# A change to a kernel

A Trainium2 kernel in raw Bass. Each change is traced through the code before it is run; then its result is given, and at the end why.

## The inputs

From the reference program:

~~~python
kernel_name = 'mk_gnn_resnorm_d4_gnn_r16_3f6014'
~~~

The reference program's inputs, by name, type and shape:

~~~text
x: float32 [1875, 256]
src: int32 [60000]
dst: int32 [60000]
edge_type_2: int32 [60000]
edge_type_8: int32 [60000]
L0_gnn_conv_weights: float32 [8, 4, 256, 64]
L0_gnn_attn_l: float32 [8, 4, 64]
L0_gnn_attn_r: float32 [8, 4, 64]
L0_gnn_h_bias: float32 [256]
L1_gnn_W_rel: float32 [2, 256, 256]
L1_gnn_b_rel: float32 [2, 256]
L1_gnn_W_ih: float32 [1024, 256]
L1_gnn_b_ih: float32 [1024]
L1_gnn_b_hh: float32 [1024]
L1_gnn_W1: float32 [128, 256]
L1_gnn_b1: float32 [128]
L1_gnn_W2: float32 [128, 128]
L1_gnn_b2: float32 [128]
L1_gnn_W3: float32 [256, 128]
L1_gnn_b3: float32 [256]
L2_gnn_W_proj1: float32 [256, 256]
L2_gnn_b_proj1: float32 [256]
L2_gnn_W_l1: float32 [256, 256]
L2_gnn_b_l1: float32 [256]
L2_gnn_W_r1: float32 [256, 256]
L2_gnn_W_proj2: float32 [256, 256]
L2_gnn_b_proj2: float32 [256]
L2_gnn_W_l2: float32 [256, 256]
L2_gnn_b_l2: float32 [256]
L2_gnn_W_r2: float32 [256, 256]
L3_gnn_weight: float32 [256, 256]
L3_gnn_attn_l: float32 [4, 64]
L3_gnn_attn_r: float32 [4, 64]
~~~

## The kernel

This version passes the check below. Parts that the changes do not touch are left out, as marked.

~~~python
import concourse.bass as bass
from concourse import mybir
from contextlib import ExitStack
F32 = mybir.dt.float32
F16 = mybir.dt.float16
BF16 = mybir.dt.bfloat16
I32 = mybir.dt.int32
SP, DVE, PE = mybir.EngineType.SP, mybir.EngineType.DVE, mybir.EngineType.PE
U16 = mybir.dt.uint16
ALU = mybir.AluOpType
ACT = mybir.ActivationFunctionType
AX = mybir.AxisListType
N = 1875
E = 60000
D = 256
P = 128
NT = -(-N // P)
NP = NT * P
NLAST = N - (NT - 1) * P
H = 4
HD = D // H
R8 = 8
R2 = 2
GR = 4
EP = GR * P * P
TILES = -(-E // P)
WIN = 16
WINS = -(-N // WIN)
NW = WINS * WIN
STEPS = E // P + WINS
SH = NT
KW = WIN * SH
PAD_DST = 2047
BIG = 1e30
EPS = 1e-5
Q = 4 * P
FW = D + H
PG = 4
NG = P // PG
OPG = PG // 2 + 1
AU = 32
AS = 8
A_N = (STEPS - AS) // AU
TABS_AT = 10
NFS = 8
SC = -(-STEPS // P)
SFULL = SC - 1
GTAIL = -(-(STEPS - SFULL * P) // PG)
KOW = PG * SC * P
assert SFULL * P <= 512 and PG * P <= 512 and PG * SC * 3 * H <= 512
GB = 7
NGB = TILES // GB
assert NGB * GB == TILES and NGB % 2 == 1
BATCH = 16 * GB
NSLOT = 3
GC_ER, GC_ET, GC_LOOP = 10, 2, 62
LINE = 4
RSTEPS = E // P + NT
RB = 4
RK, PACK = 4, 4096
OPACK = 2 ** 15
assert STEPS % 2 == 0 and AU % 2 == 0 and KW * WINS < OPACK
RBLK = -(-TILES // RB)
RRING = 32
NRB = RRING // RB
RG = 8
RGRP = -(-RSTEPS // RG)
RB8 = 8
ORING = 3
assert NT <= RRING - RB and RRING % RB == 0 and RG == 2 * RB
GROUPS = [(t, min(t + 4, NT)) for t in range(0, NT, 4)]
CW = NW // 4
CN = 3 * P
NC = NP // CN
STRIDE = -(-STEPS // LINE) * LINE
A_SLO, A_KEY, A_DJ, A_IDX, A_WS, A_WI, A_IOT = (STRIDE * i for i in range(7))
A_SEL = 7 * STRIDE
A_F = A_SEL + GR * STEPS
A_SUM = A_F + 4 * Q
A_DG = A_SUM + H * STEPS
A_BIG = A_DG + Q
A_W0 = A_BIG
A_XT0 = A_W0 + 2 * R8 * D
A_FS = A_XT0 + 2 * NP
A_IE = A_DG
A_RING = A_BIG
A_KO = A_RING + 2 * GB * FW
A_OHT = A_KO + 2048
A_ERW = A_OHT + 2048
A_ERS = A_ERW + WINS * 3 * H // 2
A_OH = A_OHT
A_SK = A_OH + AS * (P // 2 + KW)
A_EV = A_ERS
A_ET = A_KO
A_SELT = A_ET + 2 * 4 * P
A_S = A_RING + 4096
A_BA = A_S + H * Q
A_FA = A_ERS
A_CIN, A_CRF, A_CRB = A_SLO, A_WS, A_WS + Q
A_FL = A_DJ
A_NF, A_NL, A_NB = A_SEL + GB * FW, A_F, A_ERS + P * SC * H
assert A_S >= A_RING + 2 * GB * FW
G_EARLY = GR - 1
B_EARLY = -(-G_EARLY * P // GB)
A_OR = 2 * NP
A_TB = A_F + Q
A_DJR = A_F + 3 * Q
A_AL = A_SUM
A_HB = A_AL + H * Q
assert A_SK + 2 * AU <= A_ERS and GB * FW <= GR * STEPS
assert A_TB % LINE == 0 and A_OR + ORING * RG * P <= A_TB and RSTEPS <= Q
A_X = 0
A_XT = A_X + 2 * NP
A_B1 = A_XT + 2 * NP
A_B2 = A_B1 + NT * (D + 2 * H)
A_CH = A_B2 + 2 * NP
A_WT = A_CH + 2 * NW
A_REM = A_WT + 12 * D
A_BI = A_REM + D
A_END = A_BI + 4 * D
MW = 3 * D // 2
A_CNT = A_B1 + NT * MW
A_FB = A_WT - RRING * FW
assert A_FB >= A_HB + D and A_OR >= A_X + NT * D
assert A_CNT + NW <= A_CH and A_B1 + R2 * NT * MW <= A_WT and A_B1 + 12 * CN <= A_CNT
SPAN = (2048 + 1 - (P - 1)) // P - 1
assert A_FS + NFS * 2 * FW <= A_END and A_BA + H * Q <= A_FA and A_FA + H * Q <= A_NB and A_NB + Q <= A_END and A_NF + Q <= A_NL and A_CRB + Q <= A_X + (NT - 1) * D and A_CIN + 2 * Q <= A_FL and A_FL + 2 * Q <= A_WS and A_ERS + P * SC * H <= A_END and A_KO + 3 * KOW // 2 <= A_ERW
def build(nc, rec, x, xT, edge0, w0, a0l, a0r, cols, hrow, wrel, brow, wih, w1, w2, w3, b3, wp1, bp1, wl1, bl1, wr1, wp2, bp2, wl2, bl2, wr2,
          wt3, a3l, a3r, out):
    ctx = ExitStack()
    with ctx:
        sb = lambda n, s, d: ctx.enter_context(nc.sbuf_tensor(n, s, d))
        sem = lambda n: ctx.enter_context(nc.semaphore(n))
        feat_t = nc.dram_tensor("feat_table", (NP * R8, FW), F32).ap()
        rows_t = nc.dram_tensor("edge_rows", (P, TILES * FW), F32).ap()
        er_t = nc.dram_tensor("er_table", (NP * R8, H), F32).ap()
        xt_t = nc.dram_tensor("xt_table", (NP, D + 2 * H), F32).ap()
        sorted_t = nc.dram_tensor("sorted_records", (EP, 4), I32).ap()
        al_t = nc.dram_tensor("al_table", (NP, H), F32).ap()
        AR = sb("arena", [P, A_END], F32)
        ADJ = sb("adjacency", [P, R2, NW * SH], U16)
# ... lines 142 to 151 left out
        GI = sb("gather_idx", [P, 2, GB], I32)
        TCOL = sb("step_tile", [P, SC], F32)
        BC = sb("bias_cols", [P, 32], F32)
        ST = sb("ln_stats", [P, NT, 6], F32)
        MV = sb("ln_mean_var", [P, NT, 2], F32)
        RS = sb("ln_rstd", [P, NT], F32)
        RC = sb("recip_count", [P, NT], F32)
# ... lines 159 to 161 left out
        SCOL = sb("step_times_128", [P, SC], F32)
        NXT = sb("next_tile", [P, GR, 4], I32)
        FLG = sb("unsorted_flag", [P, 1], I32)
        FLF = sb("unsorted_count", [P, 3], F32)
        RD = sb("lane_ends", [P, 2, GR * H], F32)
        BANKS = ctx.enter_context(nc.psum_tensor("bank", [P, 8 * 512], F32))
        PS = [BANKS[:, 512 * i:512 * (i + 1)] for i in range(8)]
        def ar(off, *dims, dt=None):
            n = 1
            for d in dims:
                n *= d
            v = AR[:, off:off + n]
            if len(dims) == 2:
                v = v.rearrange("p (a b) -> p a b", b=dims[1])
            elif len(dims) == 3:
                v = v.rearrange("p (a b c) -> p a b c", b=dims[1], c=dims[2])
            return v
        EARLY = ADJ[:, :, :].rearrange("p r k -> p (r k)").bitcast(F32)
        RL = EARLY[:, 0:4 * Q].bitcast(I32)
        RLv = RL.rearrange("p (n f) -> p n f", f=4)
        LI = EARLY[:, 4 * Q:5 * Q].bitcast(I32)
        LJ = EARLY[:, 5 * Q:6 * Q].bitcast(I32)
        IDm = EARLY[:, 7 * Q:8 * Q]
        AT = EARLY[:, 8 * Q:8 * Q + 4 * Q * 2].rearrange("p (a n) -> p a n", a=2)
        TMP = EARLY[:, 16 * Q:20 * Q]
        VL = EARLY[:, 20 * Q:20 * Q + 128].rearrange("p (k n) -> p k n", k=2)
        ELS = EARLY[:, 21 * Q:21 * Q + NT * 64].rearrange("p (t n) -> p t n", n=64)
        SB0 = 24 * Q
        DT = EARLY[:, SB0:SB0 + Q]
        DLO, DHI = EARLY[:, SB0 + Q:SB0 + 2 * Q], EARLY[:, SB0 + 2 * Q:SB0 + 3 * Q]
        RT = EARLY[:, SB0 + 3 * Q:SB0 + 7 * Q].bitcast(I32)
        LD = EARLY[:, SB0 + 7 * Q:SB0 + 8 * Q]
# ... lines 194 to 196 left out
        CUR = EARLY[:, SB0 + 10 * Q + 16:SB0 + 10 * Q + 32]
        TOT = EARLY[:, SB0 + 10 * Q + 32:SB0 + 10 * Q + 48]
        RNK = EARLY[:, SB0 + 10 * Q + 48:SB0 + 10 * Q + 52]
        POS = EARLY[:, SB0 + 10 * Q + 52:SB0 + 10 * Q + 53].bitcast(I32)
        RS4 = EARLY[:, SB0 + 10 * Q + 56:SB0 + 10 * Q + 60].bitcast(I32)
        NTL = GR * P
        CMR = EARLY[:, SB0:SB0 + Q].bitcast(F16)[:, 0:RSTEPS]
        WSR = EARLY[:, SB0 + Q:SB0 + Q + RSTEPS]
        IDR = EARLY[:, SB0 + 2 * Q:SB0 + 2 * Q + RSTEPS]
        IDI = EARLY[:, SB0 + 3 * Q:SB0 + 3 * Q + RSTEPS].bitcast(I32)
        SELR = EARLY[:, 53 * Q:53 * Q + GR * RSTEPS // 2].bitcast(F16).rearrange("p (g s) -> p g s", g=GR)
        SEL16 = EARLY[:, 50 * Q:50 * Q + GR * STEPS // 2].bitcast(F16).rearrange("p (g s) -> p g s", g=GR)
        FL16 = EARLY[:, SB0 + 4 * Q:SB0 + 4 * Q + 3 * Q // 2].bitcast(F16).rearrange("p (f n) -> p f n", f=3)
        SLO, KEY, DJ, IDX, WS, IOT = (ar(o, STEPS) for o in (A_SLO, A_KEY, A_DJ, A_IDX, A_WS, A_IOT))
        OFF = ar(A_WI, STEPS // 2).bitcast(I32)
        WSI = ar(A_WS, STEPS).bitcast(I32)
        WSI2 = WSI.rearrange("p (n k) -> p n k", k=2)
        SEL = ar(A_SEL, GR, STEPS)
        Fl = ar(A_F, 4, Q)
        DST = Fl[:, 2, :].rearrange("p (g e) -> p g e", g=GR)
        SUM = ar(A_SUM, Q, H)
        AL = ar(A_AL, Q, H)
        DJR = ar(A_DJR, RSTEPS)
        RTAB = ar(A_TB, RSTEPS).bitcast(I32)
        HB = ar(A_HB, D)
        OHR = ar(A_OR, ORING, RG * P)
        DG = EARLY[:, 43 * Q:44 * Q]
        LKEY = EARLY[:, 44 * Q:44 * Q + GR * (P + 1)].rearrange("p (g e) -> p g e", g=GR)
        KEY16 = EARLY[:, 47 * Q:47 * Q + SC * P // 2].bitcast(F16).rearrange("p (c e) -> p c e", e=P)
        OFFP = EARLY[:, 45 * Q + 8:45 * Q + 8 + P * SC].bitcast(I32)
        ERF = EARLY[:, 48 * Q:48 * Q + WINS * H].rearrange("p (w h) -> p w h", h=H)
        ERG = EARLY[:, 49 * Q:49 * Q + WINS * H].rearrange("p (w h) -> p w h", h=H)
        OHS = [AR[:, A_OH + k * (P // 2 + KW):A_OH + k * (P // 2 + KW) + P // 2].bitcast(F16) for k in range(AS)]
        OHK = [AR[:, A_OH + k * (P // 2 + KW) + P // 2:A_OH + (k + 1) * (P // 2 + KW)].bitcast(F16) for k in range(AS)]
        EV = [AR[:, A_EV + k * KW:A_EV + (k + 1) * KW].bitcast(U16).rearrange("p (r k) -> p r k", r=R2) for k in range(AS)]
        W0 = ar(A_W0, 2, R8 * D)
        XT0 = ar(A_XT0, 2, NP)
        FS = ar(A_FS, NFS, 2 * FW).rearrange("p k (r d) -> p k r d", d=FW)
        IE = ar(A_IE, Q).bitcast(I32)
        SLOT = [ar(o, GB, FW) for o in (A_RING, A_RING + GB * FW, A_SEL)]
        KO = [AR[:, A_KO + k * KOW // 2:A_KO + (k + 1) * KOW // 2].bitcast(F16) for k in range(3)]
        ERW = AR[:, A_ERW:A_ERS].bitcast(BF16)
        ERWv = ERW.rearrange("p (w q h) -> p w q h", q=3, h=H)
        ERS, ERSf = AR[:, A_ERS:A_ERS + P * SC * H].rearrange("p (a c h) -> p a c h", c=SC, h=H), ar(A_ERS, P * SC * H)
        ET, SELT = ar(A_ET, 2, 4 * P), ar(A_SELT, 2, 4 * P)
        S, FA, BA = ar(A_S, H, Q), ar(A_FA, H, Q), ar(A_BA, H, Q)
        FL = ar(A_FL, 2, Q)
        NF, NL, NB, CRF, CRB = (ar(o, Q)[0:H, :] for o in (A_NF, A_NL, A_NB, A_CRF, A_CRB))
        CIF, CIB = (ar(A_CIN + Q * j, Q)[0:H, :] for j in range(2))
        UNR = EARLY[0:H, 43 * Q:44 * Q]
        FB, FBf = ar(A_FB, RRING, FW), ar(A_FB, RRING * FW)
        SK = ar(A_SK, 2, AU)
        SLO_KEY = ar(A_SLO, 2, STRIDE)
        X, XT = ar(A_X, NT, D), ar(A_XT, 2, NP)
        B1, B2 = ar(A_B1, NT, D), ar(A_B2, NT, D)
        MT = [AR[:, A_B1 + MW * i:A_B1 + MW * (i + 1)] for i in range(R2 * NT)]
        CNTS = ar(A_CNT, NW)
        def parts(i):
            return [MT[i].bitcast(BF16)[:, D * q:D * (q + 1)] for q in range(3)]
        WIDE = [AR[:, A_B1 + D * i:A_B1 + D * (i + 1)] for i in range(R2 * NT)]
        def chunk(at, k, wide):
            if wide:
                return AR[:, at[1] + k * NW:at[1] + (k + 1) * NW]
            return AR[:, at[0] + k * NW // 2:at[0] + (k + 1) * NW // 2].bitcast(F16)
        REM = ar(A_REM, D)
        CH1, CH2 = (A_XT + 2 * NP - NW, A_B1 + R2 * NT * D), (A_CH, A_CH)
        CNTX = ar(A_XT, NW)
# ... lines 264 to 268 left out
        CH = ar(A_CH, 2, NW)
        HC = [ar(A_WT + 1024 + k * 2 * CN, 2, CN) for k in range(2)]
        WREL = ar(A_WT, 2 * R2, D).rearrange("p (k r) n -> p k r n", k=2)
        WIH = ar(A_WT + 1024, 2, 3 * D)
# ... lines 273 to 277 left out
        BROW = ar(A_BI, 4 * D)
        BPF = AR[:, A_BI:A_BI + 2 * D].bitcast(BF16)
        BP = BPF.rearrange("p (b n) -> p b n", n=D)
        BHI, BMID, BLO = (AR[:, A_CH + 2 * D * j:A_CH + 2 * D * (j + 1)].bitcast(BF16) for j in range(3))
        BREM = ar(A_CH + 6 * D, 4 * D)
        GT = ar(A_B1, 6, CN)
        CC, HN, X1, X2 = ar(A_B1 + 6 * CN, 2, CN), ar(A_B1 + 8 * CN, 2, CN), ar(A_B1 + 10 * CN, CN), ar(A_B1 + 11 * CN, CN)
        names = """bias_ready turn_cols kb_mm ld_rec ld_w0 ld_xt ld_at ld_e3 consts fields idx_mm idx_ev vl_done tab_mm tab_ev tab_st feat_mm
            feat_ev diag_done bc_mm sel_free collected cmp_done ws_mm selr_ready djr_mm sel_ready fld_mm fld_ev steps_done a_oh a_mm a_ev a_add
            pool_link lane_mm lane_ev flags_in flags_mm tail_ready tail_mm cin_ready cin_mm exp_ready exp_done
            alpha_ready als_mm als_ev r_oh r_wgt r_mm ld_hb ld_x ld_bc ld_wt1 ht_ready ht_add
            var_ready std_ready ln_done xt_mm xt_eva xt_evd h_mm h_ev m_mm m_ev chunk_ready chunk_used agg_eva
# ... lines 290 to 295 left out
        g_done = [sem(f"scores_gathered{i}") for i in range(NSLOT)]
        row_dma = [sem(f"row_buffer_moved{i}") for i in range(NRB)]
        fs_all = [16 * len(range(k, 4 * NT, NFS)) for k in range(NFS)]
        g3 = [sem(f"rows_gathered{i}") for i in range(len(GROUPS))]
        r_st = [sem(f"rows_stored{i}") for i in range(NSLOT)]
        REL = S3.rearrange("p a b -> p (a b)")[0:1, 0:RBLK - NRB].bitcast(I32)
        def offsets(engine, step, n, most, table=OFF):
            return nc.values_load_multi_w_load_instructions(
                table[0:1, bass.ds(step, n)],
                engines=[engine], min_val=0, max_val=most,
                skip_runtime_bounds_check_because="window and tile numbers of the walk stay in range for any sorted edges")[1]
        def kc_total(n):
            return PG // 2 * n + min(n, GTAIL)
        block = ctx.enter_context(nc.Block())
        @block.sync
        def _(sp):
            sp.dma_start(RL.rearrange("p (g n) -> p g n", g=GR),
# ... lines 313 to 327 left out
            def store_scores():
                sp.wait_ge(s["tab_ev"], 2)
                sp.dma_start(er_t.rearrange("(t p r) h -> p t (r h)", p=P, r=R8), ELS[:, :, 32:64]).then_inc(s["er_st"], 16)
            for i in range(NT * 4):
                if i == 0:
                    store_scores()
                sp.wait_ge(s["feat_ev"], i + 1)
                sp.wait_ge(s["tab_st"], i + 1)
                c, k = i % 4, i % NFS
                sp.dma_start(ftr[i // 4, :, 2 * c:2 * c + 2, :], FS[:, k, :, :]).then_inc(row_dma[k], 16)
            rows_b = rows_t.rearrange("p (t d) -> p t d", d=FW)
            for b in range(NGB):
                k = b % NSLOT
                sp.wait_ge(g_done[k], BATCH * (b // NSLOT + 1))
                sp.dma_start(rows_b[:, GB * b:GB * (b + 1), :], SLOT[k]).then_inc(r_st[k], 16)
            for k in range(NSLOT):
                sp.wait_ge(r_st[k], 16 * ((NGB + NSLOT - 1 - k) // NSLOT))
            sp.dma_start(HB[0:1, :], hrow).then_inc(s["ld_hb"], 16)
            def first_weights():
                for r in range(R2):
                    sp.dma_start(WREL[:, :, r, :], wrel[r, :, :].rearrange("(k p) n -> p k n", k=2)).then_inc(s["ld_wt1"], 16)
                for i, b in enumerate((brow[0:1, :], brow[1:2, :], b3)):
                    sp.dma_start(BROW[0:3, D * i:D * (i + 1)], b.broadcast_to([3, D])).then_inc(s["ld_wt1"], 16)
            def load_x():
                sp.wait_ge(s["a_add"], STEPS + 1)
                sp.wait_ge(s["ht_ready"], 1)
                sp.dma_start(X[:, 0:NT - 1, :], x[0:(NT - 1) * P, :].rearrange("(t p) d -> p t d", p=P)).then_inc(s["ld_x"], 16)
                sp.dma_start(X[0:NLAST, NT - 1, :], x[(NT - 1) * P:N, :]).then_inc(s["ld_x"], 16)
            for b in range(RBLK):
                t0, t1 = RB * b, min(RB * (b + 1), TILES)
                if b == 0:
                    sp.wait_ge(s["collected"], NGB)
                if b == (A_S - A_FB) // (RB * FW):
                    sp.wait_ge(s["als_mm"], H)
                if b >= NRB:
# ... lines 363 to 400 left out
        def _(pool):
            g = nc.gpsimd
            g.memset(ident[:, :], 0.0).then_inc(s["pool_link"], 1)
            g.memset(ones[:, :], 1.0)
            g.memset(ones16[:, :], 1.0)
            pool.wait_ge(s["pool_link"], 1)
            g.affine_select(out=ident[:, :], in_=ident[:, :], compare_op=ALU.not_equal, fill=1.0, base=0,
                            pattern=[[-1, P]], channel_multiplier=1)
            g.memset(ident16[:, :], 0.0).then_inc(s["pool_link"], 1)
            pool.wait_ge(s["pool_link"], 2)
            g.affine_select(out=ident16[:, :], in_=ident16[:, :], compare_op=ALU.not_equal, fill=1.0, base=0,
                            pattern=[[-1, P]], channel_multiplier=1)
            g.iota(iota128[:, :], pattern=[[1, P]], base=0, channel_multiplier=0, allow_small_or_imprecise_dtypes=True)
            g.iota(iota480[:, :], pattern=[[1, R2 * KW]], base=0, channel_multiplier=0, allow_small_or_imprecise_dtypes=True)
            g.iota(iota16[:, :], pattern=[[1, WIN]], base=0, channel_multiplier=0, allow_small_or_imprecise_dtypes=True)
            g.iota(IOT, pattern=[[1, STEPS]], base=0, channel_multiplier=0, allow_small_or_imprecise_dtypes=True)
            g.iota(pcol[:, :], pattern=[[P, GR]], base=0, channel_multiplier=1, allow_small_or_imprecise_dtypes=True)
            g.iota(w16col[:, :], pattern=[[0, 1]], base=0, channel_multiplier=WIN, allow_small_or_imprecise_dtypes=True)\
             .then_inc(s["consts"], 1)
            pool.wait_ge(s["flag_ready"], 1)
            unsorted = pool.value_load(FLG[0:1, 0:1], min_val=0, max_val=EP)
            with pool.If(unsorted >= 1):
                g.memset(TRI, 1.0).then_inc(s["srt_t"], 1)
                g.memset(TRIT, 1.0).then_inc(s["srt_t"], 1)
                pool.wait_ge(s["srt_t"], 2)
                g.affine_select(out=TRI, in_=TRI, compare_op=ALU.is_gt, fill=0.0, base=0,
                                pattern=[[-1, P]], channel_multiplier=1)
                g.affine_select(out=TRIT, in_=TRIT, compare_op=ALU.is_gt, fill=0.0, base=0,
                                pattern=[[1, P]], channel_multiplier=-1).then_inc(s["srt_tv"], 1)
                with pool.Fori(0, NTL) as i:
                    pool.wait_ge(s["srt_e"], i + 1)
                    pool.sem_inc(s["pool_gate"], 1)
                    g.indirect_dma_start(out=sorted_t, out_offset=bass.IndirectOffsetOnAxis(ap=POS, axis=0),
                                         in_=RS4, in_offset=None).then_inc(s["srt_put"], 16)
                pool.wait_ge(s["srt_put"], 16 * NTL)
                pool.dma_start(RL.rearrange("p (g n) -> p g n", g=GR),
                               sorted_t.rearrange("(g t e) f -> t g (e f)", g=GR, t=P)).then_inc(s["ld_sorted"], 16)
            pool.wait_ge(s["er_st"], 16)
            pool.dma_start(ERF, er_t[0:NW * R8, :].rearrange("(w c) h -> c w h", c=P)).then_inc(s["er_ld"], 16)
            g.memset(SUM[:, TILES:Q, :], 0.0).then_inc(s["pool_link"], 1)
            pool.wait_ge(s["idx_ev"], 1)
            for k in range(NFS):
                pool.wait_ge(row_dma[k], fs_all[k])
            pool.wait_ge(s["sel_free"], 1)
            for b in range(NGB):
                k = b % NSLOT
                if b >= NSLOT:
                    pool.wait_ge(r_st[k], 16 * (b // NSLOT))
                    pool.wait_ge(s["collected"], b - NSLOT + 1)
                for j in range(GB):
                    g.indirect_dma_start(out=SLOT[k][:, j, :], out_offset=None, in_=feat_t,
                                         in_offset=bass.IndirectOffsetOnAxis(ap=IE[:, GB * b + j:GB * b + j + 1], axis=0))\
                     .then_inc(g_done[k], 16)
            pool.wait_ge(s["ld_e3"], 16)
            pool.wait_ge(s["t_st"], 32 * len(GROUPS))
            for t in range(NT):
                g.indirect_dma_start(out=AG3[:, t, :], out_offset=None, in_=al_t,
                                     in_offset=bass.IndirectOffsetOnAxis(ap=E3[:, 0, t:t + 1], axis=0)).then_inc(g3[t // 4], 16)
                g.indirect_dma_start(out=G3[:, t, :], out_offset=None, in_=xt_t,
                                     in_offset=bass.IndirectOffsetOnAxis(ap=E3[:, 1, t:t + 1], axis=0)).then_inc(g3[t // 4], 16)
        @block.scalar
        def _(act):
            a = nc.scalar
            def row_scores(i):
                c, k = i % 4, i % NFS
                a.activation(FS[:, k, :, D:FW], ELS[:, i // 4, 8 * c:8 * c + 8].rearrange("p (r h) -> p r h", h=H), ACT.Copy).then_inc(s["tab_st"], 1)
            for i in range(NT * 4):
                if i == NFS:
# ... lines 469 to 472 left out
                if i >= NFS:
                    act.wait_ge(row_dma[i % NFS], 16 * (i // NFS))
                a.activation(FS[:, i % NFS, :, 0:D], PS[i % 4][:, :].rearrange("p (r d) -> p r d", d=D), ACT.Copy).then_inc(s["feat_ev"], 1)
                if i >= NFS:
                    row_scores(i)
            def collect(b):
                act.wait_ge(g_done[b % NSLOT], BATCH * (b // NSLOT + 1))
                a.activation(SUM[:, GB * b:GB * (b + 1), :], SLOT[b % NSLOT][:, :, D:FW], ACT.Copy).then_inc(s["collected"], 1)
            ZN = NW * SH * R2 // 2
            Z0 = 44 * Q
            ZW = Z0 // NG
            def zero(lo, hi):
                return a.activation(EARLY[:, lo:hi], ones[:, 0:1].to_broadcast([P, hi - lo]), ACT.Copy, scale=0.0)
# ... lines 486 to 490 left out
            for g in range(NG):
                if g >= 3:
                    act.wait_ge(s["er_mm"], g - 2)
                for j in range(PG // 2, PG):
                    act.wait_ge(s["kb_mm"], PG * g + j + 1)
                    a.activation(KO[g % 3][:, 512 * j:512 * j + SFULL * P], PS[j][:, 0:SFULL * P], ACT.Copy).then_inc(s["kc_ev"], 1)
                if g < GTAIL:
                    a.activation(KO[g % 3][:, PG * 512:PG * 512 + PG * P], PS[6 + g % 2][:, 0:PG * P], ACT.Copy)\
                     .then_inc(s["kc_ev"], 1)
                zero(ZW * g, ZW * (g + 1))
                if g % 3 == 0 and g:
                    collect(g // 3 - 1)
            act.wait_ge(s["er_mm"], NG)
            for c in range(SC):
                act.wait_ge(s["et_mm"], c + 1)
                if c >= 2:
                    act.wait_ge(s["sc_mm"], c - 1)
                n = min(P, STEPS - P * c)
                a.activation(ET[0:n, c % 2, :], PS[4 + c % 2][0:n, :], ACT.Copy).then_inc(s["et_ev"], 1)
                z = Z0 + (ZN - Z0) // SC * c
                cleared = zero(z, z + (ZN - Z0) // SC if c < SC - 1 else ZN)
                if c % 2:
                    collect(GC_ER + c // 2)
            cleared.then_inc(s["a_add"], 1)
            def a_evac(i, st):
                act.wait_ge(s["a_mm"], i * AU + (st + 1))
                a.activation(EV[st % AS].rearrange("p r k -> p (r k)"), PS[4 + st % 4][:, 0:R2 * KW], ACT.Copy)\
                 .then_inc(s["a_ev"], 1)
            for st in range(AS):
                a_evac(0, st)
            got = GC_ER + GC_ET
            for n in range(A_N):
                for u in range(AU):
                    a_evac(n, AS + u)
                    due = GC_ER + GC_ET + (GC_LOOP - GC_ER - GC_ET) * (AU * n + u + 1) // (A_N * AU)
                    while got < due:
                        collect(got)
                        got += 1
            for st in range(AS + A_N * AU, STEPS):
                a_evac(0, st)
            for b in range(got, B_EARLY):
                collect(b)
            for g in range(GR):
                if g == G_EARLY:
                    for b in range(max(got, B_EARLY), NGB):
                        collect(b)
                act.wait_ge(s["lane_mm"], g + 1)
                a.activation(S[:, :, P * g:P * (g + 1)], PS[g][:, :].rearrange("p (h e) -> p h e", h=H), ACT.Copy)\
                 .then_inc(s["lane_ev"], 1)
# ... lines 540 to 542 left out
            for h in range(H):
                act.wait_ge(s["als_mm"], h + 1)
                a.activation(AL[:, :, h], PS[h][:, :], ACT.Copy).then_inc(s["als_ev"], 1)
            def ln_sqrt(n):
                act.wait_ge(s["var_ready"], n)
                a.activation(RS[:, :], MV[:, :, 1], ACT.Sqrt).then_inc(s["std_ready"], 1)
            def xt_evac(n):
                for q in range(4):
                    act.wait_ge(s["xt_mm"], 8 * n + 2 * q + 1)
                    w = min(512, NP - 512 * q)
                    a.activation(XT[:, 0, 512 * q:512 * q + w], PS[2 * q][:, 0:w], ACT.Copy).then_inc(s["xt_eva"], 1)
            ln_sqrt(1)
            xt_evac(0)
            act.wait_ge(s["ld_bc"], 16)
            def message(n, bank, wide):
                dst = WIDE[n % (R2 * NT)] if wide else parts(n % (R2 * NT))[0]
                a.activation(dst, PS[bank][:, 0:D], ACT.Relu).then_inc(s["hi_ready"], 1)
            def messages1(wide):
# ... lines 561 to 574 left out
                for c in range(R2 * SH):
# ... lines 576 to 578 left out
                    a.activation(chunk(CH1, c % 2, wide), ADJ[:, r, :].rearrange("p (n s) -> p n s", s=SH)[:, :, sh],
                                 ACT.Copy).then_inc(s["chunk_ready"], 1)
            act.wait_ge(s["flag_ready"], 2)
            large = act.value_load(FLG[0:1, 0:1], min_val=0, max_val=P)
# ... lines 583 to 586 left out
            def agg_evac(dst, total):
                act.wait_ge(s["chunk_used"], total)
                for j in range(4):
                    a.activation(dst[:, 1, CW * j:CW * (j + 1)], PS[4 + j][:, 0:CW], ACT.Copy).then_inc(s["agg_eva"], 1)
            agg_evac(XT, R2 * SH)
            funcs = (ACT.Sigmoid, ACT.Sigmoid, ACT.Tanh, ACT.Tanh, ACT.Sigmoid, ACT.Sigmoid)
# ... lines 593 to 606 left out
            for v in range(2):
                def messages2(wide):
                    def cast(c):
                        if c >= 2:
                            act.wait_ge(s["chunk_used"], (R2 + v) * SH + c - 1)
                        a.activation(chunk(CH2, c % 2, wide), ADJ[:, 0, :].rearrange("p (n s) -> p n s", s=SH)[:, :, c],
                                     ACT.Copy).then_inc(s["chunk_ready"], 1)
                    for t in range(NT):
                        act.wait_ge(s["p_mm"], NT * v + t + 1)
# ... lines 616 to 631 left out
            for t in range(NT):
                act.wait_ge(s["t_mm"], t + 1)
                a.activation(XT3[:, t, :], PS[t % 4][:, 0:D + 2 * H], ACT.Copy).then_inc(s["t_ev"], 1)
            for q, (t0, t1) in enumerate(GROUPS):
                act.wait_ge(s["s3_ready"], q + 1)
# ... lines 637 to 640 left out
        def _(dve):
            v = nc.vector
            chain = [0]
            def link(ins):
                chain[0] += 1
                ins.then_inc(s["dve_link"], 1)
                dve.wait_ge(s["dve_link"], chain[0])
            LDv = LD.rearrange("p (g e) -> p g e", g=GR)
            LIf = EARLY[:, 7 * Q:8 * Q].rearrange("p (g e) -> p g e", g=GR)
            def sort_records():
                n = [0]
                def slink(ins):
                    n[0] += 1
                    ins.then_inc(s["srt_link"], 1)
                    dve.wait_ge(s["srt_link"], n[0])
# ... lines 656 to 681 left out
                K = 3
# ... lines 683 to 757 left out
            CMP = TMP[:, 0:STEPS // 2 + 1].bitcast(F16)[:, 0:STEPS]
            v.tensor_scalar(CMP, IOT, cnt[:, 1:2], None, ALU.is_ge).then_inc(s["cmp_done"], 1)
# ... lines 760 to 772 left out
            v.tensor_copy(FL16.rearrange("p f n -> p (f n)"), Fl[:, 0:3, :].rearrange("p f n -> p (f n)")).then_inc(s["sel_ready"], 1)
            dve.wait_ge(s["fld_mm"], 1)
            v.tensor_copy(SLO[:, 0:512], PS[4][:, :])
            v.tensor_copy(SLO[:, 512:STEPS], PS[5][:, 0:STEPS - 512]).then_inc(s["fld_ev"], 1)
# ... lines 777 to 796 left out
            v.scalar_tensor_tensor(RTAB, IDI, float(FW * PACK), WSR, ALU.mult, ALU.add).then_inc(s["steps_done"], 1)
# ... lines 798 to 810 left out
            v.scalar_tensor_tensor(DJR, WSR, -float(P) / D, PS[4][:, 0:RSTEPS], ALU.mult, ALU.add).then_inc(s["sel_free"], 1)
# ... lines 812 to 835 left out
            def rest_of_links(k):
                if k == 0:
                    v.memset(NB[:, Q - 1:Q], 0.0)
                    link(v.tensor_tensor(NB[:, 0:Q - 1], UNR[:, 0:Q - 1], NL[:, 1:Q], ALU.mult))
                else:
                    row = (NB, NL)[k - 1]
                    link(v.tensor_scalar(row, row, -1.0, BIG, ALU.add, ALU.mult))
# ... lines 843 to 851 left out
            def compare(g):
                for j in range(PG // 2):
                    dve.wait_ge(s["kb_mm"], PG * g + j + 1)
                    v.tensor_scalar(KO[g % 3][:, 512 * j:512 * j + SFULL * P], PS[j][:, 0:SFULL * P], pcol[:, 0:1], None, ALU.is_equal)\
                     .then_inc(s["oht"], 1)
                dve.wait_ge(s["kc_ev"], kc_total(g + 1))
                half = KO[g % 3][:, PG // 2 * 512:KOW if g < GTAIL else PG * SFULL * P]
                v.tensor_scalar(half, half, pcol[:, 0:1], None, ALU.is_equal).then_inc(s["oht"], 1)
            def sum_parts(g):
                dve.wait_ge(s["er_mm"], g + 1)
                n = PG * SC
                v.tensor_reduce(ERSf[:, n * H * g:n * H * (g + 1)],
                                PS[4 + g % 2][:, 0:n * 3 * H].rearrange("p (s q h) -> p s h q", q=3, h=H), AX.X, ALU.add)\
                 .then_inc(s["er_red"], 1)
# ... lines 866 to 872 left out
            for c in range(SC):
                n = min(P, STEPS - P * c)
                if c >= 2:
                    dve.wait_ge(s["sc_mm"], c - 1)
                v.tensor_scalar(SELT[0:n, c % 2, :], IOT[0:n, 0:Q], TCOL[0:n, c:c + 1], None, ALU.is_equal).then_inc(s["selt"], 1)
            link(v.tensor_scalar(WSI, WS, float(KW), None, ALU.mult))
            link(v.tensor_single_scalar(OFF, WSI2[:, :, 1], 15, ALU.logical_shift_left))
            link(v.tensor_tensor(OFF, OFF, WSI2[:, :, 0], ALU.bitwise_or))
            def pair_offsets(step, n):
                low = KW * (WINS - 1)
                pairs = offsets(DVE, step, n // 2, low * (OPACK + 1))
                at = []
                for pair in pairs:
                    for half in (pair & (OPACK - 1), pair >> 15):
                        at.append(nc.s_assert_within(half, 0, low, skip_runtime_bounds_check_because="a window's number times its width"))
                return at
            def onehots(st, lo, key):
                v.tensor_scalar(OHS[st % AS], iota128[:, :], lo, None, ALU.is_equal)
                v.tensor_scalar(OHK[st % AS], iota480[:, :], key, None, ALU.is_equal).then_inc(s["a_oh"], 1)
            def add_step(i, st, off):
                dve.wait_ge(s["a_ev"], i * AU + (st + 1))
                dve.wait_ge(s["a_add"], i * AU + (st + 1))
                dst = ADJ[:, :, bass.ds(off, KW)]
                v.tensor_tensor(dst, dst, EV[st % AS], ALU.add).then_inc(s["a_add"], 1)
            dve.wait_ge(s["a_add"], 1)
            def step_cols(st):
                return SLO[:, st:st + 1], KEY[:, st:st + 1]
            for st in range(AS):
                onehots(st, *step_cols(st))
            with dve.Fori(0, A_N) as i:
                offs = pair_offsets(i * (AU // 2), AU)
                dve.wait_ge(s["a_oh"], i * AU + AS)
                v.tensor_copy(SK, SLO_KEY[:, :, bass.ds(i * AU + AS, AU)]).then_inc(s["turn_cols"], 1)
                dve.wait_ge(s["turn_cols"], i + 1)
                for u in range(AU):
# ... lines 908 to 910 left out
            for st in range(A_N * AU, STEPS):
                add_step(0, st, offs[st - A_N * AU])
                if st + AS < STEPS:
                    onehots(AS + st, *step_cols(AS + st))
            dve.wait_ge(s["a_add"], STEPS + 1)
            v.memset(X[:, NT - 1, :], 0.0).then_inc(s["ht_ready"], 1)
            flat = lambda ap: ap.rearrange("p h n -> p (h n)")
# ... lines 918 to 920 left out
            def scan(dst, src, back, ops, heads, lo, hi):
                rev = (lambda ap: ap[:, ::-1]) if back else (lambda ap: ap)
                for h in heads:
                    ins = v.tensor_tensor_scan(rev(dst[:, h, P * lo:P * hi]), rev(FL[:, back, P * lo:P * hi]),
                                               rev(src[:, h, P * lo:P * hi]), -BIG if ops[0] == ALU.add else 0.0, *ops)
                return ins
# ... lines 927 to 966 left out
            def weigh(b):
                t0, t1 = RB * b, min(RB * (b + 1), TILES)
                dve.wait_ge(row_dma[b % NRB], fs_all[b % NRB] + 16 * (b // NRB + 1))
                q = RB * (b % NRB)
                rows = FB[:, q:q + t1 - t0, 0:D].rearrange("p t (h d) -> p t h d", h=H)
                al = AL[:, t0:t1, :].rearrange("p t (h a) -> p t h a", a=1).to_broadcast([P, t1 - t0, H, HD])
                v.tensor_tensor(rows, rows, al, ALU.mult).then_inc(s["r_wgt"], 1)
            def places(i):
                n = min(RG, RSTEPS - RG * i)
                if i >= ORING:
                    dve.wait_ge(s["r_mm"], RG * (i - ORING + 1))
                v.tensor_tensor(OHR[:, i % ORING, 0:n * P].rearrange("p (s j) -> p s j", j=P),
                                iota128[:, :].rearrange("p (a j) -> p a j", a=1).to_broadcast([P, n, P]),
                                DJR[:, RG * i:RG * i + n].rearrange("p (s a) -> p s a", a=1).to_broadcast([P, n, P]),
                                ALU.is_equal).then_inc(s["r_oh"], 1)
            dve.wait_ge(s["alpha_ready"], H)
            for k in range(NSLOT):
                dve.wait_ge(r_st[k], 16 * ((NGB + NSLOT - 1 - k) // NSLOT))
            for i in range(RGRP):
                places(i)
                if i == 0:
# ... lines 988 to 1023 left out
            def xt_evac(n):
                for q in range(4):
                    dve.wait_ge(s["xt_mm"], 8 * n + 2 * q + 2)
                    w = min(512, NP - 512 * q)
                    v.tensor_copy(XT[:, 1, 512 * q:512 * q + w], PS[2 * q + 1][:, 0:w]).then_inc(s["xt_evd"], 1)
            def bias_parts(n):
                row = lambda ap: ap[0:3, 0:n * D]
                part = lambda q: ident[0:3, q:q + 1]
                link(v.tensor_copy(row(BHI), row(BROW)))
                link(v.tensor_tensor(row(BREM), row(BROW), row(BHI), ALU.subtract))
                link(v.tensor_copy(row(BMID), row(BREM)))
                link(v.tensor_tensor(row(BLO), row(BREM), row(BMID), ALU.subtract))
                link(v.tensor_scalar(row(BPF), row(BHI), part(0), None, ALU.mult))
                link(v.scalar_tensor_tensor(row(BPF), row(BMID), part(1), row(BPF), ALU.mult, ALU.add))
                v.scalar_tensor_tensor(row(BPF), row(BLO), part(2), row(BPF), ALU.mult, ALU.add).then_inc(s["bias_ready"], 1)
                dve.wait_ge(s["bias_ready"], n - 2)
# ... lines 1040 to 1043 left out
            def rest(n, slot, bank, done, before):
                hi, mid, lo = parts(slot)
                dve.wait_ge(s["hi_ready"], n + 1)
                if before:
                    dve.wait_ge(done, before)
                link(v.scalar_tensor_tensor(REM, PS[bank][:, 0:D], 0.0, hi, ALU.max, ALU.subtract))
                link(v.tensor_copy(mid, REM))
                v.tensor_tensor(lo, REM, mid, ALU.subtract).then_inc(done, 1)
            def no_rest(n, done):
                dve.wait_ge(s["hi_ready"], n + 1)
                dve.sem_inc(s["dve_link"], 2)
                dve.sem_inc(done, 1)
# ... lines 1056 to 1063 left out
            def agg_evac(dst, total):
                dve.wait_ge(s["chunk_used"], total)
                for j in range(4):
                    v.tensor_copy(dst[:, 0, CW * j:CW * (j + 1)], PS[j][:, 0:CW])
                v.memset(dst[:, :, NW:NP], 0.0).then_inc(s["agg_evd"], 1)
# ... lines 1069 to 1184 left out
        def _(pe):
# ... lines 1186 to 1215 left out
            def score_tables():
                pe.wait_ge(s["vl_done"], 4)
                for t in range(NT):
                    for k in range(2):
                        ins = mm(PS[6 + t // 8][:, 64 * (t % 8):64 * (t % 8 + 1)], XT0[:, k, P * t:P * (t + 1)],
                                 VL[:, k, :], start=(k == 0), stop=(k == 1))
                ins.then_inc(s["tab_mm"], 1)
            def last_destinations():
                pe.wait_ge(s["diag_done"], 1)
                pe.wait_ge(s["idx_ev"], 1)
                mm(PS[4][:, :], ones[:, :], DG, start=True, stop=True).then_inc(s["bc_mm"], 1)
            def windows_begun():
                pe.wait_ge(s["tab_ev"], 2)
                pe.wait_ge(s["cmp_done"], 1)
                CMP = TMP[:, 0:STEPS // 2 + 1].bitcast(F16)[:, 0:STEPS]
                mm(PS[5][:, :], ones16[:, :], CMP[:, 0:512], start=True, stop=True)
                mm(PS[6][:, 0:STEPS - 512], ones16[:, :], CMP[:, 512:STEPS], start=True, stop=True)
                mm(PS[7][:, 0:RSTEPS], ones16[:, :], CMR, start=True, stop=True).then_inc(s["ws_mm"], 1)
            def select(lhs, b0):
                for (bank, lo, hi) in ((b0, 0, 512), (b0 + 1, 512, STEPS)):
                    for g in range(GR):
                        ins = mm(PS[bank][:, 0:hi - lo], lhs(g), SEL16[:, g, lo:hi], start=(g == 0), stop=(g == GR - 1))
                return ins
            def step_field(n, f):
                if n == 0:
                    pe.wait_ge(s["sel_ready"], 1)
                if n >= 2:
                    pe.wait_ge(s["fld_ev"], n - 1)
                select(lambda g: FL16[:, f, P * g:P * (g + 1)], 4 + 2 * (n % 2)).then_inc(s["fld_mm"], 1)
            def step_keys(c):
                pe.wait_ge(s["fld_ev"], 2)
                if c >= 2:
                    pe.wait_ge(s["key_ev"], c - 1)
                n = min(P, STEPS - P * c)
                for g in range(GR):
                    ins = mm(PS[6 + c % 2][0:n, 0:P + 1], SEL[:, g, P * c:P * c + n], LKEY[:, g, :],
                             start=(g == 0), stop=(g == GR - 1))
                ins.then_inc(s["key_mm"], 1)
            def row_places():
                pe.wait_ge(s["selr_ready"], 1)
                pe.wait_ge(s["steps_done"], 1)
                for g in range(GR):
                    ins = mm(PS[4][:, 0:RSTEPS], FL16[:, 2, P * g:P * (g + 1)], SELR[:, g, :], start=(g == 0), stop=(g == GR - 1))
                ins.then_inc(s["djr_mm"], 1)
            between = {TABS_AT: score_tables, 16: last_destinations, 19: windows_begun, 22: lambda: step_field(0, 0),
                       24: lambda: step_field(1, 2), 27: lambda: step_field(2, 1)}
# ... lines 1262 to 1265 left out
            for i in range(4 * NT):
# ... lines 1267 to 1269 left out
                if i >= 4:
                    pe.wait_ge(s["feat_ev"], i - 3)
                for k in range(2):
                    ins = mm(PS[c][:, :], XT0[:, k, P * t:P * (t + 1)], W0[:, k, 512 * c:512 * (c + 1)],
# ... lines 1274 to 1279 left out
            ins.then_inc(s["flags_mm"], 1)
            pe.wait_ge(s["steps_done"], 1)
            pe.wait_ge(s["erw_ready"], 1)
            pe.wait_ge(s["key_ev"], SC)
            pe.wait_ge(s["feat_ev"], NT * 4)
            def broadcast_keys(g):
                for j in range(PG):
# ... lines 1287 to 1298 left out
            def er_group(g):
                offs = offsets(PE, PG * SC * g, PG * SC, 3 * H * (WINS - 1), OFFP)
                pe.wait_ge(s["oht"], OPG * (g + 1))
                if g >= 2:
                    pe.wait_ge(s["er_red"], g - 1)
                for j in range(PG):
                    for c in range(SC if g < GTAIL else SFULL):
                        k = SC * j + c
                        lo = 512 * j + P * c if c < SFULL else 512 * PG + P * j
                        ins = mm(PS[4 + g % 2][:, 3 * H * k:3 * H * (k + 1)], KO[g % 3][:, lo:lo + P],
                                 ERW[:, bass.ds(offs[k], 3 * H)], start=True, stop=True)
                ins.then_inc(s["er_mm"], 1)
# ... lines 1311 to 1316 left out
            def step_transposes(c):
                n = min(P, STEPS - P * c)
                if c >= 2:
                    pe.wait_ge(s["et_ev"], c - 1)
                for h in range(H):
                    ins = tr(PS[4 + c % 2][0:n, P * h:P * (h + 1)], ERS[:, 0:n, c, h], ident[:, :])
                ins.then_inc(s["et_mm"], 1)
            step_transposes(0)
            for c in range(SC):
# ... lines 1326 to 1330 left out
                for g in range(GR):
                    ins = mm(PS[g][:, :], SELT[0:n, c % 2, P * g:P * (g + 1)], ET[0:n, c % 2, :], start=(c == 0), stop=False)
                ins.then_inc(s["sc_mm"], 1)
            pe.wait_ge(s["steps_done"], 1)
            def count(i, st):
                pe.wait_ge(s["a_oh"], i * AU + (st + 1))
                if st >= 4:
                    pe.wait_ge(s["a_ev"], i * AU + (st - 3))
                mm(PS[4 + st % 4][:, 0:R2 * KW], OHS[st % AS], OHK[st % AS], start=True, stop=True).then_inc(s["a_mm"], 1)
            for st in range(AS):
                count(0, st)
            with pe.Fori(0, A_N) as i:
                for u in range(AU):
                    count(i, AS + u)
            for st in range(AS + A_N * AU, STEPS):
                count(0, st)
            pe.wait_ge(s["collected"], B_EARLY)
            pe.wait_ge(s["pool_link"], 3)
            for g in range(GR):
                if g == G_EARLY:
                    pe.wait_ge(s["collected"], NGB)
                for h in range(H):
                    ins = mm(PS[g][:, P * h:P * (h + 1)], SUM[:, P * g:P * (g + 1), h], ident[:, :],
                             start=False, stop=(h == H - 1))
                ins.then_inc(s["lane_mm"], 1)
            pe.wait_ge(s["a_ev"], STEPS)
            for n in range(2):
                for i, (src, e, bank) in enumerate(((FA, P - 1, 5), (BA, 0, 4))):
# ... lines 1359 to 1368 left out
            def bias_rows(t):
                mm(BANKS[:, D * t:D * (t + 1)], ones[0:1, :], HB[0:1, :], start=(t % 2 == 0), stop=False, skip_group_check=True)
# ... lines 1371 to 1396 left out
            def transpose_x(n, src, ready, before):
                for q in range(4):
                    pe.wait_ge(ready, before + q + 1)
                    for k in range(2):
                        for j in range(min(4, NT - 4 * q)):
                            ins = tr(PS[2 * q + k][:, P * j:P * (j + 1)], src[:, 4 * q + j, P * k:P * (k + 1)], ident[:, :])
                        ins.then_inc(s["xt_mm"], 1)
                pe.wait_ge(s["xt_eva"], 4 * (n + 1))
                pe.wait_ge(s["xt_evd"], 4 * (n + 1))
# ... lines 1406 to 1409 left out
            def hidden(i):
                r, c = i // NC, i % NC
                if i >= 2:
                    pe.wait_ge(s["h_ev"], 2 * (i - 1))
                for fo in range(2):
                    for k in range(2):
                        ins = mm(PS[2 * (i % 2) + fo][:, 0:CN], WREL[:, k, r, P * fo:P * (fo + 1)],
                                 XT[:, k, CN * c:CN * (c + 1)], start=(k == 0), stop=(k == 1))
                    ins.then_inc(s["h_mm"], 1)
# ... lines 1419 to 1435 left out
                def products(wide):
                    for c in range(n):
                        pe.wait_ge(s["chunk_ready"], first + c + 1)
                        ch = chunk(at, c % 2, wide)
                        ms = [WIDE[c]] if wide else parts(c)
                        for q, m in enumerate(ms):
                            for fo in range(2):
                                for j in range(4):
                                    ins = mm(PS[4 * fo + j][:, 0:CW], m[:, P * fo:P * (fo + 1)], ch[:, CW * j:CW * (j + 1)],
                                             start=(c == 0 and q == 0), stop=(c == n - 1 and q == len(ms) - 1))
                        ins.then_inc(s["chunk_used"], 1)
# ... lines 1447 to 1454 left out
            def gates(c):
                for j in range(6):
                    if c:
                        pe.wait_ge(s["gate_ev"], 6 * c - 5 + j)
                    for k in range(2):
                        ins = mm(PS[j][:, 0:CN], WIH[:, k, P * j:P * (j + 1)], XT[:, k, CN * c:CN * (c + 1)],
                                 start=(k == 0), stop=(k == 1))
                    ins.then_inc(s["gate_mm"], 1)
# ... lines 1463 to 1553 left out
def kernel(**inputs):
    import concourse.bacc as bacc
    from concourse.bass_utils import run_bass_kernel_spmd as run
    nc = bacc.Bacc("TRN2", target_bir_lowering=False, num_devices=1)
    arrays, args = {}, []
    for name, a in layout(inputs):
        arrays["in_" + name] = a
        args.append(nc.dram_tensor("in_" + name, a.shape, mybir.dt.from_np(a.dtype), kind="ExternalInput").ap())
    args.append(nc.dram_tensor("out_0", (N, D), F32, kind="ExternalOutput").ap())
    build(nc, *args)
    r = run(nc, [arrays], core_ids=[0])
    return r.results[0]["out_0"]
~~~

## The check

Each version is built for the chip and then run in the instruction-level simulator with its race detector on. The run must end, and the outputs must be finite and agree with the reference within bounds. A version can fail by a data race, a semaphore race, a deadlock, NaN or inf, wrong values, a read of memory that it has not written, or a refusal by the build. The simulator fills memory that was never written with NaN and refuses most reads of bytes that still belong to an earlier tile.

## Change 1, to the kernel above

~~~diff
--- before.py
+++ after.py
@@ -53,7 +53,6 @@
 assert NGB * GB == TILES and NGB % 2 == 1
 BATCH = 16 * GB
 NSLOT = 3
-GC_ER, GC_ET, GC_LOOP = 10, 2, 62
 LINE = 4
 RSTEPS = E // P + NT
 RB = 4
@@ -283,7 +282,7 @@
         GT = ar(A_B1, 6, CN)
         CC, HN, X1, X2 = ar(A_B1 + 6 * CN, 2, CN), ar(A_B1 + 8 * CN, 2, CN), ar(A_B1 + 10 * CN, CN), ar(A_B1 + 11 * CN, CN)
         names = """bias_ready turn_cols kb_mm ld_rec ld_w0 ld_xt ld_at ld_e3 consts fields idx_mm idx_ev vl_done tab_mm tab_ev tab_st feat_mm
-            feat_ev diag_done bc_mm sel_free collected cmp_done ws_mm selr_ready djr_mm sel_ready fld_mm fld_ev steps_done a_oh a_mm a_ev a_add
+            feat_ev diag_done bc_mm sel_free cmp_done ws_mm selr_ready djr_mm sel_ready fld_mm fld_ev steps_done a_oh a_mm a_ev a_add
             pool_link lane_mm lane_ev flags_in flags_mm tail_ready tail_mm cin_ready cin_mm exp_ready exp_done
             alpha_ready als_mm als_ev r_oh r_wgt r_mm ld_hb ld_x ld_bc ld_wt1 ht_ready ht_add
             var_ready std_ready ln_done xt_mm xt_eva xt_evd h_mm h_ev m_mm m_ev chunk_ready chunk_used agg_eva
@@ -297,7 +296,7 @@
         row_dma = [sem(f"row_buffer_moved{i}") for i in range(NRB)]
         fs_all = [16 * len(range(k, 4 * NT, NFS)) for k in range(NFS)]
         g3 = [sem(f"rows_gathered{i}") for i in range(len(GROUPS))]
-        r_st = [sem(f"rows_stored{i}") for i in range(NSLOT)]
+        r_st = [sem(f"rows_and_scores_moved{i}") for i in range(NSLOT)]
         REL = S3.rearrange("p a b -> p (a b)")[0:1, 0:RBLK - NRB].bitcast(I32)
         def offsets(engine, step, n, most, table=OFF):
             return nc.values_load_multi_w_load_instructions(
@@ -306,6 +305,8 @@
                 skip_runtime_bounds_check_because="window and tile numbers of the walk stay in range for any sorted edges")[1]
         def kc_total(n):
             return PG // 2 * n + min(n, GTAIL)
+        def moved(k, batches):
+            return 32 * ((batches + NSLOT - 1 - k) // NSLOT)
         block = ctx.enter_context(nc.Block())
         @block.sync
         def _(sp):
@@ -339,9 +340,10 @@
             for b in range(NGB):
                 k = b % NSLOT
                 sp.wait_ge(g_done[k], BATCH * (b // NSLOT + 1))
+                sp.dma_start(SUM[:, GB * b:GB * (b + 1), :], SLOT[k][:, :, D:FW]).then_inc(r_st[k], 16)
                 sp.dma_start(rows_b[:, GB * b:GB * (b + 1), :], SLOT[k]).then_inc(r_st[k], 16)
             for k in range(NSLOT):
-                sp.wait_ge(r_st[k], 16 * ((NGB + NSLOT - 1 - k) // NSLOT))
+                sp.wait_ge(r_st[k], moved(k, NGB))
             sp.dma_start(HB[0:1, :], hrow).then_inc(s["ld_hb"], 16)
             def first_weights():
                 for r in range(R2):
@@ -355,8 +357,6 @@
                 sp.dma_start(X[0:NLAST, NT - 1, :], x[(NT - 1) * P:N, :]).then_inc(s["ld_x"], 16)
             for b in range(RBLK):
                 t0, t1 = RB * b, min(RB * (b + 1), TILES)
-                if b == 0:
-                    sp.wait_ge(s["collected"], NGB)
                 if b == (A_S - A_FB) // (RB * FW):
                     sp.wait_ge(s["als_mm"], H)
                 if b >= NRB:
@@ -445,8 +445,7 @@
             for b in range(NGB):
                 k = b % NSLOT
                 if b >= NSLOT:
-                    pool.wait_ge(r_st[k], 16 * (b // NSLOT))
-                    pool.wait_ge(s["collected"], b - NSLOT + 1)
+                    pool.wait_ge(r_st[k], 32 * (b // NSLOT))
                 for j in range(GB):
                     g.indirect_dma_start(out=SLOT[k][:, j, :], out_offset=None, in_=feat_t,
                                          in_offset=bass.IndirectOffsetOnAxis(ap=IE[:, GB * b + j:GB * b + j + 1], axis=0))\
@@ -475,9 +474,6 @@
                 a.activation(FS[:, i % NFS, :, 0:D], PS[i % 4][:, :].rearrange("p (r d) -> p r d", d=D), ACT.Copy).then_inc(s["feat_ev"], 1)
                 if i >= NFS:
                     row_scores(i)
-            def collect(b):
-                act.wait_ge(g_done[b % NSLOT], BATCH * (b // NSLOT + 1))
-                a.activation(SUM[:, GB * b:GB * (b + 1), :], SLOT[b % NSLOT][:, :, D:FW], ACT.Copy).then_inc(s["collected"], 1)
             ZN = NW * SH * R2 // 2
             Z0 = 44 * Q
             ZW = Z0 // NG
@@ -498,8 +494,6 @@
                     a.activation(KO[g % 3][:, PG * 512:PG * 512 + PG * P], PS[6 + g % 2][:, 0:PG * P], ACT.Copy)\
                      .then_inc(s["kc_ev"], 1)
                 zero(ZW * g, ZW * (g + 1))
-                if g % 3 == 0 and g:
-                    collect(g // 3 - 1)
             act.wait_ge(s["er_mm"], NG)
             for c in range(SC):
                 act.wait_ge(s["et_mm"], c + 1)
@@ -509,8 +503,6 @@
                 a.activation(ET[0:n, c % 2, :], PS[4 + c % 2][0:n, :], ACT.Copy).then_inc(s["et_ev"], 1)
                 z = Z0 + (ZN - Z0) // SC * c
                 cleared = zero(z, z + (ZN - Z0) // SC if c < SC - 1 else ZN)
-                if c % 2:
-                    collect(GC_ER + c // 2)
             cleared.then_inc(s["a_add"], 1)
             def a_evac(i, st):
                 act.wait_ge(s["a_mm"], i * AU + (st + 1))
@@ -518,22 +510,12 @@
                  .then_inc(s["a_ev"], 1)
             for st in range(AS):
                 a_evac(0, st)
-            got = GC_ER + GC_ET
             for n in range(A_N):
                 for u in range(AU):
                     a_evac(n, AS + u)
-                    due = GC_ER + GC_ET + (GC_LOOP - GC_ER - GC_ET) * (AU * n + u + 1) // (A_N * AU)
-                    while got < due:
-                        collect(got)
-                        got += 1
             for st in range(AS + A_N * AU, STEPS):
                 a_evac(0, st)
-            for b in range(got, B_EARLY):
-                collect(b)
             for g in range(GR):
-                if g == G_EARLY:
-                    for b in range(max(got, B_EARLY), NGB):
-                        collect(b)
                 act.wait_ge(s["lane_mm"], g + 1)
                 a.activation(S[:, :, P * g:P * (g + 1)], PS[g][:, :].rearrange("p (h e) -> p h e", h=H), ACT.Copy)\
                  .then_inc(s["lane_ev"], 1)
@@ -981,7 +963,7 @@
                                 ALU.is_equal).then_inc(s["r_oh"], 1)
             dve.wait_ge(s["alpha_ready"], H)
             for k in range(NSLOT):
-                dve.wait_ge(r_st[k], 16 * ((NGB + NSLOT - 1 - k) // NSLOT))
+                dve.wait_ge(r_st[k], moved(k, NGB))
             for i in range(RGRP):
                 places(i)
                 if i == 0:
@@ -1344,11 +1326,13 @@
                     count(i, AS + u)
             for st in range(AS + A_N * AU, STEPS):
                 count(0, st)
-            pe.wait_ge(s["collected"], B_EARLY)
+            for k in range(NSLOT):
+                pe.wait_ge(r_st[k], moved(k, B_EARLY))
             pe.wait_ge(s["pool_link"], 3)
             for g in range(GR):
                 if g == G_EARLY:
-                    pe.wait_ge(s["collected"], NGB)
+                    for k in range(NSLOT):
+                        pe.wait_ge(r_st[k], moved(k, NGB))
                 for h in range(H):
                     ins = mm(PS[g][:, P * h:P * (h + 1)], SUM[:, P * g:P * (g + 1), h], ident[:, :],
                              start=False, stop=(h == H - 1))
~~~

### Trace

1. Hunks in order.
   - `GC_ER, GC_ET, GC_LOOP` is deleted.
   - `collected` leaves the semaphore names.
   - `r_st` semaphores are renamed; the helper `moved(k, batches)` is added.
   - SP batch loop: a new DMA from `SLOT[k][:, :, D:FW]` into `SUM`, +16 on `r_st[k]`; the final waits become `moved(k, NGB)`.
   - SP row-load loop: `wait_ge(s["collected"], NGB)` at `b == 0` is deleted.
   - Pool: the `r_st` wait becomes `32 * (b // NSLOT)` and the `collected` wait goes.
   - ACT: `collect` and all its calls go (er groups, ET loop, adjacency loop, lanes).
   - DVE: the `r_st` wait before `places` uses `moved`.
   - PE: both `collected` waits before the lane transposes become `r_st` waits.

2. Constants. TILES = 469, NGB = 67, WINS = 118, STEPS = 468 + 118 = 586, SC = 5, STRIDE = 588, FW = 260. B_EARLY = ceil(384/7) = 55. `moved(k, 55)` gives 32·19, 32·18, 32·18 for k = 0, 1, 2. Batches 0, 3, ..., 54 are 19 batches, and the other two slots have 18 each. `moved(k, 67)` gives 32·23, 32·22, 32·22. These agree with the batch counts.

3. Can a wait on `r_st[k]` be met by increments of a later batch? SP issues batch 3's DMAs only after `g_done[0]` reaches 224, which needs batch 3's gathers, and Pool issues those after `r_st[0] >= 32`. Middle trip b = 57: Pool waits for `r_st[0] >= 608`, so nothing of batch 57 can increment before all 19 earlier pairs have landed. Last trip b = 66 waits for 32·22. Two DMAs share a semaphore, and the Trainium skill's DMA page warns that an intermediate count does not tell which bytes landed. Here each awaited value is the full total of everything issued so far, so both copies have landed at that point.

4. Is the new DMA legal? SBUF to SBUF, F32 to F32, partitions from dim 0, 7 runs of 16 bytes per partition, issued from SP. Few descriptors, no cast, no PSUM. It is legal.

5. Does the `SUM` write come too early for those bytes? A_SEL = 4116, A_F = 4116 + 2344 = 6460, A_SUM = 8508, and `SUM` ends at 10556. `Fl` ends at 8508, IE starts at A_DG = 8508 + 2344 = 10852, HB occupies 10556..10812. Pool's memset covers only tiles 469..511 and precedes the gathers. The first copy follows `sel_free`. No printed early tenant shares 8508..10384. PE reads `SUM` after the `r_st` waits: g = 0..2 reads tiles 0..383, and 55 batches give 385 tiles. `AL`, on the same bytes, is written after `als_mm`, which follows the lanes on PE.

6. Does Pool still protect the slots? Both reads of `SLOT[k]` are now DMAs counted in `r_st[k]`, and 32 per earlier batch covers both. The indirect gather into the slot then has its readers finished.

7. Deadlock? SP waits for `g_done`, Pool for `r_st`, and PE for `r_st`; none of the three needs PE lanes or ACT copies. With ACT's collects gone, the ACT order keeps `a_evac` and the lane evacuations, whose producers are PE alone. No cycle appears.

8. Which orders went away with SP's wait for `collected` = 67? Before, ACT made the last collects after the whole er phase, the ET loop, all 586 `a_evac` calls and lane evacuations 0..2. So the wait held the `FB` loads behind everything ACT had observed by then. Now SP passes `r_st` = `moved(k, NGB)`, which depends only on Pool's gathers and SP's own copies. Pool's own conditions are `idx_ev`, `row_dma`, `sel_free` and `r_st`, and all of them can be met before the er phase ends.

9. What do the loads of `FB` overwrite? A_BIG = A_RING = 10852 + 512 = 11364. A_B1 = 7680, A_B2 = 11640, A_CH = 15480, A_WT = 15480 + 3776 = 19256. A_FB = 19256 − 32·260 = 10936. A block is RB·FW = 1040 words:
   - block 0: 10936..11976
   - block 1: 11976..13016
   - block 2: 13016..14056
   - block 3: 14056..15096
   - block 4: 15096..16136

   A_S = 11364 + 4096 = 15460, so `(A_S - A_FB) // (RB * FW)` = 4524 // 1040 = 4. The `als_mm` wait comes only before block 4; blocks 0..3 do not have it.

10. Blocks 0..2 cover IE (to 11364), `SLOT[0]` (11364..13184) and part of `SLOT[1]` (13184..15004). The gathers have finished by `g_done` and the reads of the slots by `r_st`, so these are ordered.

11. Does block 3 leave the ring? A_KO = A_RING + 2·GB·FW = 11364 + 3640 = 15004. Block 3 runs to 15096, so it covers 92 words from A_KO on. `KO[0]` starts at 15004 with KOW/2 = 1280 words; `ET` starts at A_ET = A_KO, so `ET[:, 0, 0:92]` lies on the same words. `KO[0]` is written by ACT or DVE (`compare` on DVE for j = 0) for groups 0, 3, ..., 30 and read by PE in `er_group`. `ET[0:n, c % 2, :]` is written by ACT for c = 0, 2, 4 and read by PE in the `sc_mm` matmuls.

12. Does a printed wait still order block 3 after those accesses? On SP, between the last `r_st` wait and block 3, the printed lines hold the HB load, the removed wait and `if b >= NRB:`, which starts at block 8. `load_x` has waits on `a_add` and `ht_ready`, but its call lies in left-out lines 363 to 400. `b == 4` is too late. Pool's chain does not pass through `er_mm`, `sc_mm` or `et_ev`. So in the printed lines nothing orders SP's write of 15004..15096 against DVE's writes of `KO[0]`, PE's reads, or ACT's writes of `ET[:, 0]`.

13. Could timing hide it? The 469 gathers are slow and would probably finish during the adjacency loop, as the old collect schedule suggests. The access is then late in practice, but a detector that asks for an ordering through semaphores would still object. A wait in the unseen part of the row loop before block 3 would close it; the printed `als_mm` guard at exactly block 4 suggests that blocks 0..3 relied on the deleted wait.

14. DVE's `places` and `weigh`: `OHR` occupies 3840..6912 over `SLOT[2]` (4116..5936); DVE waits for `alpha_ready` and the full `r_st`, so it is ordered. PE's lane matmuls into banks 0..3 follow PE's own `sc_mm` matmuls into the same banks and are ordered on PE.

15. Weighing. The score path itself, its counts and slot reuse hold. The one fault found is the lost ordering of row block 3 against `KO[0]` and `ET[:, 0]`, a 92-word overlap of an SP DMA write with DVE, ACT and PE accesses. It does not depend on data and would appear first as a data race; wrong values would need the load to really arrive early. Doubt remains over the left-out SP lines and over how the detector treats accesses far apart in time. The forecast is a data race.

Verdict before the run: it fails with a data race (chance of passing: 27 in 100).

### Result

The version failed with a data race.

~~~text
RaceCondition: Single-core race (core 0)
WRITE(arena) without proper synchronization with prior op READ(arena) which is PE instruction #976, but this WRITE is only synchronized with PE instructions through #207. The current op is SDMA packets on HWDGE queue of SP (qSPDynamicHW) engines 0,1,2,3,4,5,6,7,8,9,10,11,12,13,14,15 (#207 on engine 0).
Prior Instruction I-14858 :  PE Matmult out=[dt.float32@bank_set+2048:[[4096, 128], [1, 12]]] in=[dt.bfloat16@arena_set:R[PE_tmp_14856][[47216, 128], [1, 12]], dt.float16@arena_set+30008:[[47216, 128], [1, 128]]] start_tensor_calc=True stop_tensor_calc=True tile_size=(128, 128) tile_position=(0, 0) 
Current Instruction I-465 :  SP DMACopy out=[dt.float32@arena_set+14056:[[23608, 128], [1, 1040]]] in=[dt.float32@edge_rows_set+3120:[[121940, 128], [1, 1040]]] queue=qSPDynamicHW mode=Copy oob_is_err=True cce_op=AluOpType.bypass single_packet=False ant_dge_precooked=True  update:S[row_buffer_moved3]+=16
~~~

## Trying a fix

Steps 11 and 12 found this. I-465 is block 3: arena 14056, edge_rows 3120, 1040 words. The prior Matmult reads `KO[0]` at fp16 offset 30008, word 15004. Waiting for all SC `sc_mm` steps before the row loop covers `KO[0]` and `ET` without restoring `collected`.

~~~diff
--- before.py
+++ after.py
@@ -358,4 +358,6 @@
             for b in range(RBLK):
                 t0, t1 = RB * b, min(RB * (b + 1), TILES)
+                if b == 0:
+                    sp.wait_ge(s["sc_mm"], SC)
                 if b == (A_S - A_FB) // (RB * FW):
                     sp.wait_ge(s["als_mm"], H)
~~~

PE increments `sc_mm` once per step, five times, after its er groups. Those groups wait for `oht`, so DVE's and ACT's `KO` writes are covered too; the ACT write of `ET` is likely covered through `et_ev` in left-out lines. No producer of `sc_mm` needs a row load, so no cycle appears. The later blocks keep `als_mm`. The remaining risk is another order that the old wait supplied to left-out SP lines. Chance of passing: 86 in 100.

The patched version passed the check.

The pass confirms that no reported race remains; the patched version was not run on a chip. The wait cures the fault and keeps the score copies as DMAs. Standing at `b == 0`, it also holds blocks 0 to 2, which step 10 found ordered, so their overlap with the `sc_mm` phase is given up; a wait before block 3 was not tried. That `et_ev` covers ACT's `ET` writes rests on left-out lines.

## Why change 1 failed

A write into reused bytes must be ordered after the reads before it: the message applies this rule, and the Trainium skill's architecture page calls unsynchronised access a real hazard. Before the change, ACT's last collects came after its `er_mm` wait and lane evacuations 0 to 2, and SP's wait for `collected` before block 0 passed that order on to the row loads, which protected these bytes. The change deleted that wait, and the `r_st` waits do not carry that order. A chip would suffer only if block 3 landed before their last uses; not run on a chip, so unclear.

The trace in hindsight. Steps 8, 9, 11 and 12 decided it.

Step 3 overstates in "each awaited value is the full total of everything issued so far". PE's early wait on slot 0 is 608, while slot 0 ends at 736 and batch 57 may already be issued. The wait is still sound, because Pool gathers batch 57 only after 608. Step 8's list of Pool's conditions leaves out `flag_ready` and `er_st`, which Pool waits for earlier in its stream; the result shows that they do not order block 3 either.

Steps 12 and 13 left open whether left-out SP lines, `load_x` among them, supply a wait before block 3; the result shows that none supplies a sufficient one. Step 13's timing of the gathers was a guess and remains unmeasured. The message does not name the `ET[:, 0]` overlap; in the patched version the `sc_mm` wait covers PE's reads of it too.

To carry over. When a semaphore is replaced by one counting only the data movement, list everything its old producer had waited for before incrementing it. Then check each later access to the same addresses, block by block, against the earlier reads and writes that only the old wait covered.
